# A change to a kernel

A Trainium2 kernel in Tile. Each change is traced through the code before it is run; then its result is given, and at the end why.

## The inputs

From the reference program:

~~~python
kernel_name = 'mk_gnn_preln_d1_gnn_r8_e6f850'
def setup_inputs(seed: int=0):
    np.random.seed(seed)
    _w = jnp.asarray
    def _rec_inputs():
        import jax
        import jax.numpy as jnp
        _gk = jax.random.key(seed)
        x = -0.000202 + 1 * jax.random.normal(jax.random.fold_in(_gk, 1), (12500, 128), jnp.float32)
        _s = jax.random.randint(jax.random.fold_in(_gk, 2), (200000,), 0, 12500, jnp.int32)
        _d = jax.random.randint(jax.random.fold_in(_gk, 3), (200000,), 0, 12500, jnp.int32)
        _loop = jnp.arange(12500, dtype=jnp.int32)
        src = jnp.concatenate([_s, _d, _loop])
        dst = jnp.concatenate([_d, _s, _loop])
        _o = jnp.argsort(dst, stable=True)
        src = src[_o]
        dst = dst[_o]
        edge_attr_20 = -8.62073e-06 + 0.999901 * jax.random.normal(jax.random.fold_in(_gk, 12), (412500, 20), jnp.float32)
        edge_weight = jax.random.uniform(jax.random.fold_in(_gk, 13), (412500,), jnp.float32, 0.0, 0.999999)
        return (x, src, dst, edge_attr_20, edge_weight)
    x, src, dst, edge_attr_20, edge_weight = _rec_inputs()
    def _L0_gnn_setup():
        import jax, jax.numpy as jnp
        import numpy as np
        N_ATOMS = 6250
        N_EDGES = 200000
        N_ATOM_BASIS = 128
        N_RBF = 20
        N_FILTERS = 128
        LOG2 = 0.6931471805599453
        def ssp(x):
            return jax.nn.softplus(x) - LOG2
        key = jax.random.key(seed)
        ks = jax.random.split(key, 16)
        x = jax.random.normal(ks[0], (N_ATOMS, N_ATOM_BASIS), dtype=jnp.float32)
        f_ij = jax.random.normal(ks[1], (N_EDGES, N_RBF), dtype=jnp.float32)
        rcut_ij = jax.random.uniform(ks[2], (N_EDGES,), dtype=jnp.float32)
        idx_i = jnp.sort(jax.random.randint(ks[3], (N_EDGES,), 0, N_ATOMS))
        idx_j = jax.random.randint(ks[4], (N_EDGES,), 0, N_ATOMS)
        s = lambda fi: 1.0 / np.sqrt(fi)
        W_in2f = jax.random.normal(ks[5], (N_ATOM_BASIS, N_FILTERS), dtype=jnp.float32) * s(N_ATOM_BASIS)
        W_f1 = jax.random.normal(ks[6], (N_RBF, N_FILTERS), dtype=jnp.float32) * s(N_RBF)
        b_f1 = jnp.zeros((N_FILTERS,), dtype=jnp.float32)
        W_f2 = jax.random.normal(ks[7], (N_FILTERS, N_FILTERS), dtype=jnp.float32) * s(N_FILTERS)
        b_f2 = jnp.zeros((N_FILTERS,), dtype=jnp.float32)
        W_o1 = jax.random.normal(ks[8], (N_FILTERS, N_ATOM_BASIS), dtype=jnp.float32) * s(N_FILTERS)
        b_o1 = jnp.zeros((N_ATOM_BASIS,), dtype=jnp.float32)
        W_o2 = jax.random.normal(ks[9], (N_ATOM_BASIS, N_ATOM_BASIS), dtype=jnp.float32) * s(N_ATOM_BASIS)
        b_o2 = jnp.zeros((N_ATOM_BASIS,), dtype=jnp.float32)
        return {'x': x, 'f_ij': f_ij, 'rcut_ij': rcut_ij, 'idx_i': idx_i, 'idx_j': idx_j, 'W_in2f': W_in2f, 'W_f1': W_f1, 'b_f1': b_f1, 'W_f2': W_f2, 'b_f2': b_f2, 'W_o1': W_o1, 'b_o1': b_o1, 'W_o2': W_o2, 'b_o2': b_o2}
    _L0_gnn_all = _L0_gnn_setup()
    _L0_gnn_in = {k: v for k, v in _L0_gnn_all.items() if k in ('W_in2f', 'W_f1', 'b_f1', 'W_f2', 'b_f2', 'W_o1', 'b_o1', 'W_o2', 'b_o2')}
    del _L0_gnn_all
    return {'x': x, 'src': src, 'dst': dst, 'edge_attr_20': edge_attr_20, 'edge_weight': edge_weight, 'L0_gnn_W_in2f': _L0_gnn_in['W_in2f'], 'L0_gnn_W_f1': _L0_gnn_in['W_f1'], 'L0_gnn_b_f1': _L0_gnn_in['b_f1'], 'L0_gnn_W_f2': _L0_gnn_in['W_f2'], 'L0_gnn_b_f2': _L0_gnn_in['b_f2'], 'L0_gnn_W_o1': _L0_gnn_in['W_o1'], 'L0_gnn_b_o1': _L0_gnn_in['b_o1'], 'L0_gnn_W_o2': _L0_gnn_in['W_o2'], 'L0_gnn_b_o2': _L0_gnn_in['b_o2']}
~~~

## The kernel

This version passes the check below. Parts that the changes do not touch are left out, as marked.

~~~python
from contextlib import ExitStack
import concourse.bass as bass
import concourse.tile as tile
from concourse import mybir
from concourse.ap import dram_disjoint_views
from concourse.masks import make_identity
from concourse._compat import with_exitstack
F32 = mybir.dt.float32
BF16 = mybir.dt.bfloat16
F16 = mybir.dt.float16
I32 = mybir.dt.int32
AF = mybir.ActivationFunctionType
ALU = mybir.AluOpType
PSUM = bass.MemoryType.PSUM
P = 128
TG = 16
CH = 512
NCHUNK = TG * P // CH
QT = CH // P
SEGS = (64, 56, 32, 24, 14, 12)
RW = P + 1
VIEWS = 16
BG = 8
ZR = 8
ZN = 4
WR = 32
UT = 6
BIG = float(1 << 11)
EPS = 1e-5
FIRST = 64
NEAR = 2 * P
def ceil_div(a, b):
    return -(-a // b)
@with_exitstack
def gnn_kernel(
# ... lines 36 to 52 left out
    out: bass.AP,
    n_edges: int,
):
    nc = tc.nc
    N, D = x.shape
    NG, _, RBF, _ = f_t.shape
    NT = NG * TG
    assert D == P and src_t.shape == (P, NT)
    NTILE = ceil_div(N, P)
    SUMT = ceil_div(N + P, P)
    parts = next(n for n in range(3, SUMT + 1) if SUMT % n == 0)
    const = ctx.enter_context(tc.tile_pool(name="const", bufs=1))
    NBLK = NTILE
    NFLAG = 6 * len(SEGS) + 9
    QB = QT * NBLK
    assert sum(SEGS) == NG
    NCH = ceil_div(n_edges, CH)
    class Segment:
        def __init__(self, k):
            self.g0 = sum(SEGS[:k])
            self.c0 = self.g0 * NCHUNK
            self.c1 = min((self.g0 + SEGS[k]) * NCHUNK, NCH)
            own = [c * CH * N // n_edges for c in (self.c0, self.c1)]
            self.b0 = max(0, own[0] - P // 2) // (P * BG) * BG
            self.b1 = min(NBLK, ceil_div(own[1] + P // 2, P * BG) * BG)
            mean = (SEGS[k] * TG * P - (own[1] - own[0])) / QT * P / N
            self.T = int(ceil_div(2 * (2 * mean + 4 * (2 * mean) ** 0.5), P))
            def low(m):
                return max(0, int(m - 5 * m ** 0.5)) // ZR * ZR
            self.low = low(mean)
            self.low_last = low(mean * (N % P or P) / P)
            self.rows = self.row(NBLK)
            self.table = tc.dram_tile([self.rows, RW], F32, name=f"slots{k}")
            self.views = dram_disjoint_views(self.table[:, :], VIEWS + 1)
            self.clears = []
            self.cleared = self.c0 + (self.c1 - self.c0) // 2 if k == 0 else self.c0
        def tiles(self, b):
            return self.T + (self.b0 <= b < self.b1)
        def row(self, b):
            return (b * self.T + min(max(b - self.b0, 0), self.b1 - self.b0)) * P
    def sbuf(name, shape, dtype=F32):
        return const.tile(shape, dtype, name=name)
    def spread(t, n):
        return t[:, None, :].to_broadcast([t.shape[0], n, P])
    QN = QT * P
    NQ = ceil_div(N, QN)
    NC = NG * NCHUNK
    NPART = ceil_div(NC, P)
    WP = 3 * WR
# ... lines 102 to 112 left out
    win, wf1, wf2, wo1, wo2 = (sbuf(n, [P, P]) for n in ("win", "wf1", "wf2", "wo1", "wo2"))
    bf1, nbf1, bo1 = (sbuf(n, [P, 1]) for n in ("bf1", "nbf1", "bo1"))
    bf2, bo2 = (sbuf(n, [P, P]) for n in ("bf2", "bo2"))
    before = sbuf("before", [P, P])
# ... lines 117 to 119 left out
    flag = sbuf("flag", [1, 1], I32)
    after = sbuf("after", [P, P], F16)
# ... lines 122 to 127 left out
    bad = sbuf("bad", [1, NFLAG])
# ... lines 129 to 133 left out
    segs = [Segment(k) for k in range(len(SEGS))]
    ln = ctx.enter_context(tc.tile_pool(name="ln", bufs=2))
    state = ctx.enter_context(tc.tile_pool(name="state", bufs=1))
    early_room = state.tile([P, NTILE * P], F32, name="early_room", tag="agg")
# ... lines 138 to 144 left out
    def early_row(k):
        return early_room[0:1, rows_at + k * NC:rows_at + (k + 1) * NC]
    first = early_row(0).bitcast(I32)
    base, last_w, strays, kept_in = (early_row(k) for k in range(1, 5))
    def load_x(q):
        n = min(QT, NTILE - q * QT)
        full = min(n, N // P - q * QT)
        xb = ln.tile([P, QT, P], F32, name="xb")
        if full < n:
            nc.vector.memset(xb[:, full:n, :], 0.0)
            nc.sync.dma_start(xb[:N % P, full, :], x[q * QN + full * P:N, :])
        if full:
            nc.sync.dma_start(xb[:, :full, :], x[q * QN:q * QN + full * P, :]
                              .rearrange("(c p) f -> p c f", p=P))
        return xb
    def first_load(i):
        h = heads[i]
        nc.sync.dma_start(first[:, h], dst_c[h, 0:1].rearrange("c o -> o c"))
    def bounds(i):
        h = heads[i]
        c0 = h.start
        while c0 < h.stop:
            t = table_of[c0]
            c1 = next((c for c in range(c0, h.stop) if table_of[c] != t), h.stop)
            nc.gpsimd.memset(base[:, c0:c1], float(tables[t][0]))
            nc.gpsimd.memset(last_w[:, c0:c1], float(tables[t][1] - WR))
            c0 = c1
    def shift(i):
        h = heads[i]
        nc.vector.tensor_sub(strays[:, h], first[:, h], base[:, h])
        nc.vector.tensor_scalar(kept_in[:, h], strays[:, h], 0.0, None, op0=ALU.max)
        nc.vector.tensor_tensor(kept_in[:, h], kept_in[:, h], last_w[:, h], op=ALU.min)
        nc.vector.tensor_copy(shifts[i], kept_in[:, h])
        nc.vector.tensor_tensor(strays[:, h], strays[:, h], kept_in[:, h], op=ALU.not_equal)
        nc.vector.tensor_reduce(bad[:, NFLAG - 1 - i:NFLAG - i], strays[:, h],
                                axis=mybir.AxisListType.X, op=ALU.max)
    def part_load(k):
        c0, n = parts_c[k]
        nc.sync.dma_start(dc[k][:n, :], dst_c[c0:c0 + n, :])
    def relative(k):
        n = parts_c[k][1]
        d0 = ln.tile([P, 1], F32, name="d0")
        nc.vector.tensor_copy(d0[:n, :], dc[k][:n, 0:1])
        nc.vector.tensor_scalar(rel[:n, k, :], dc[k][:n, :], d0[:n, :], None, op0=ALU.subtract)
    def rel_store(k):
        c0, n = parts_c[k]
        nc.sync.dma_start(rel_d[c0:c0 + n, :], rel[:n, k, :])
    def ranges(psum):
        ends = ln.tile([P, 2, NPART], F32, name="ends", bufs=1)
# ... lines 194 to 200 left out
        worst = ln.tile([P, 1], F32, name="worst_rel", bufs=1)
        nc.vector.tensor_reduce(worst, ends, axis=mybir.AxisListType.XY, op=ALU.max)
        nbad = psum.tile([P, QT, P], F32, name="nbad", tag="acc")[:1, 0, :1]
        nc.tensor.matmul(nbad, worst, ones, start=True, stop=True)
# ... lines 205 to 243 left out
        nc.vector.scalar_tensor_tensor(after, ident, BIG, after, op0=ALU.mult, op1=ALU.add)
        nc.vector.tensor_scalar(rest_of, after, -1.0, 1.0, op0=ALU.mult, op1=ALU.add)
    def biases(psum):
        nc.vector.tensor_scalar(nbf1, bf1, -1.0, None, op0=ALU.mult)
        left = ln.tile([1, P], F32, name="bf2_left", bufs=1)
        b12 = psum.tile([P, QT, P], F32, name="b12", tag="acc")[0:1, 0, :]
        nc.tensor.matmul(b12, bf1, wf2, start=True, stop=True)
        nc.vector.tensor_add(left, b12, bf2[0:1, :])
        for k in range(3):
            part = ln.tile([1, P], BF16, name="bf2_part", bufs=3)
            nc.vector.tensor_copy(part, left)
            if k < 2:
                nc.vector.tensor_sub(left, left, part)
            nc.sync.dma_start(bf2_p[k:k + 1, :], part)
    def late_loads():
        nc.sync.dma_start(wo1, w_o1)
        nc.sync.dma_start(wo2, w_o2)
        nc.sync.dma_start(bo1, b_o1[:, None])
        nc.sync.dma_start(bo2, b_o2[None, :].to_broadcast([P, P]))
    early = {}
    def make_h(q, psum):
        n = min(QT, NTILE - q * QT)
        xb = early.pop(q, None)
        if xb is None:
            xb = load_x(q)
            for _ in range(3):
                yield
        st = ln.tile([P, QT, 6], F32, name="st")
        mv = ln.tile([P, QT, 2], F32, name="mv")
# ... lines 273 to 275 left out
        rs = ln.tile([P, QT], F32, name="rs")
        nc.scalar.activation(rs[:, :n], mv[:, :n, 1], AF.Ln, bias=eps)
        nc.scalar.activation(rs[:, :n], rs[:, :n], AF.Exp, scale=-0.5)
        yield
        ve = ln.tile([P, QT], F32, name="ve")
        nc.vector.tensor_scalar(ve[:, :n], mv[:, :n, 1], EPS, -0.5, op0=ALU.add, op1=ALU.mult)
        r2 = ln.tile([P, QT], F32, name="r2")
        nc.vector.tensor_mul(r2[:, :n], rs[:, :n], rs[:, :n])
        nc.vector.tensor_mul(r2[:, :n], r2[:, :n], ve[:, :n])
        nc.vector.scalar_tensor_tensor(rs[:, :n], r2[:, :n], 1.5, rs[:, :n],
                                       op0=ALU.add, op1=ALU.mult)
        for i in range(n):
            nc.vector.tensor_scalar(xb[:, i, :], xb[:, i, :], mv[:, i, 0:1], rs[:, i:i + 1],
                                    op0=ALU.subtract, op1=ALU.mult)
        yield
        xps = psum.tile([P, QT, P], F32, name="xps", tag="acc")
        for i in range(n):
            nc.tensor.transpose(xps[:, i, :], xb[:, i, :], ident)
        xT = ln.tile([P, QT, P], F32, name="xT")
        nc.scalar.activation(xT[:, :n, :], xps[:, :n, :], AF.Relu)
        yield
        hps = psum.tile([P, QT, P], F32, name="hps", tag="acc")
        for i in range(n):
            nc.tensor.matmul(hps[:, i, :], xT[:, i, :], win, start=True, stop=True)
        hb = ln.tile([P, QT, 3, P], BF16, name="hb")
        nc.scalar.activation(hb[:, :n, 0, :], hps[:, :n, :], AF.Copy)
        yield
        left = ln.tile([P, QT, P], F32, name="left")
        nc.vector.tensor_sub(left[:, :n, :], hps[:, :n, :], hb[:, :n, 0, :])
        nc.scalar.activation(hb[:, :n, 1, :], left[:, :n, :], AF.Copy)
        yield
        nc.vector.tensor_sub(hb[:, :n, 2, :], left[:, :n, :], hb[:, :n, 1, :])
        for (b, rows), table in zip(tables, h3_t):
            lo = max(0, b - q * QN) // P
            hi = min(n, (b + rows - q * QN) // P)
            if lo < hi:
                r = q * QN + lo * P - b
                nc.sync.dma_start(
                    table[r:r + (hi - lo) * P, :].rearrange("(c p) f -> p c f", p=P),
                    hb[:, lo:hi, :, :].rearrange("p c k f -> p c (k f)"))
                if b + rows == QN:
                    yield
            if q == NQ - 1:
                for r in range(NTILE * P - b, rows, P):
                    if r >= 0:
                        nc.sync.dma_start(table[r:r + P, :], none)
        nc.sync.dma_start(
            h3[q * QN:q * QN + n * P, :].rearrange("(c p) f -> p c f", p=P),
            hb[:, :n, :, :].rearrange("p c k f -> p c (k f)"))
        yield
    def softplus_parts(a, r, z, bias):
        nc.scalar.activation(a, z, AF.Abs, bias=bias)
        nc.scalar.activation(r, z, AF.Relu, bias=bias)
    def softplus_end(a, r):
        nc.scalar.activation(a, a, AF.Exp, scale=-1.0)
        nc.scalar.activation(a, a, AF.Ln, bias=half, scale=0.5)
        nc.vector.tensor_add(r, r, a)
    def finish(t0, n, sT, edge, quad, psum):
        n0 = t0 * P
        full = min(n, N // P - t0)
        rest = N - n0 - full * P if full < n else 0
        xo = quad.tile([P, QT, P], F32, name="xo")
        pieces = []
        if full:
            pieces.append((P, slice(0, full), slice(n0, n0 + full * P)))
        if rest:
            pieces.append((rest, slice(full, n), slice(n0 + full * P, N)))
        for p, cs, rows in pieces:
            nc.scalar.dma_start(xo[:p, cs, :], x[rows, :].rearrange("(c p) f -> p c f", p=p))
        z = psum.tile([P, 2, CH], F32, name="z_out", tag="z")[:, 0, :n * P]
        nc.tensor.matmul(z, wo1, sT, start=True, stop=True)
        a = edge.tile([P, QT, P], F32, name="a_out")
        r = edge.tile([P, QT, P], F32, name="r_out")
        a_n = a[:, :n, :].rearrange("p c f -> p (c f)")
        r_n = r[:, :n, :].rearrange("p c f -> p (c f)")
        softplus_parts(a_n, r_n, z, bo1)
        softplus_end(a_n, r_n)
        v = psum.tile([P, QT, P], F32, name="v_out", tag="v", bufs=3)
        for i in range(n):
            nc.tensor.matmul(v[:, i, :], r[:, i, :], wo2, start=True, stop=True)
        for p, cs, rows in pieces:
            xi = xo[:p, cs, :]
            nc.vector.tensor_add(xi, xi, spread(bo2[:p, :], xi.shape[1]))
            nc.vector.tensor_add(xi, xi, v[:p, cs, :])
            nc.sync.dma_start(out[rows, :].rearrange("(c p) f -> p c f", p=p), xi)
    def anyway(edge, quad, psum):
        none = edge.tile([P, SUMT // parts * P], F32, name="none", bufs=1)
        nc.vector.memset(none, 0.0)
        rows = sums[:, :].rearrange("(p a c) f -> a p (c f)", p=P, a=parts)
        for a in range(parts):
            nc.sync.dma_start(rows[a], none)
        with tc.For_i(0, NG, 1) as g:
            f = edge.tile([P, CH], F32, name="f")
            for j in range(NCHUNK):
                nc.sync.dma_start(f[32 * j:32 * j + RBF, :],
                                  f_t[bass.ds(g, 1), j].rearrange("b k n -> k (b n)"))
            ends = []
            for name, t in (("src", src_t), ("dst", dst_t)):
                e = edge.tile([P, TG], I32, name=name)
                nc.sync.dma_start(e, t[:, bass.ds(g * TG, TG)])
                ends.append(e)
            rcut = edge.tile([P, TG], F32, name="rcut")
            nc.sync.dma_start(rcut, rcut_t[:, bass.ds(g * TG, TG)])
            src = edge.tile([P, TG], F32, name="src_f")
            nc.vector.tensor_copy(src, ends[0])
            a = edge.tile([P, NCHUNK, CH], F32, name="a")
            r = edge.tile([P, NCHUNK, CH], F32, name="r")
            for c in range(NCHUNK):
                z = psum.tile([P, 2, CH], F32, name="z")[:, 0, :]
                nc.tensor.matmul(z, wf1[32 * c:32 * c + RBF, :], f[32 * c:32 * c + RBF, :],
                                 start=True, stop=True)
                softplus_parts(a[:, c, :], r[:, c, :], z, bf1)
            softplus_end(a, r)
            count = edge.tile([P, TG], F32, name="count")
            other = edge.tile([P, TG], F32, name="other")
            row = edge.tile([P, TG], I32, name="row")
            for t in range(TG):
                c, i = divmod(t, QT)
                nodes = psum.tile([P, P], F32, name="nodes")
                nc.tensor.transpose(nodes, src[:, t:t + 1].to_broadcast([P, P]), ident)
                same = quad.tile([P, P], F32, name="same")
                nc.vector.tensor_scalar(same, nodes, src[:, t:t + 1], rcut[:, t:t + 1],
                                        op0=ALU.is_equal, op1=ALU.mult)
                mark = quad.tile([P, P], F32, name="mark")
# ... lines 400 to 403 left out
                nc.vector.tensor_scalar(other[:, one], src[:, one], -1.0, spare,
                                        op0=ALU.mult, op1=ALU.add)
                nc.vector.scalar_tensor_tensor(other[:, one], count[:, one], 0.0, other[:, one],
                                               op0=ALU.is_gt, op1=ALU.mult)
                nc.vector.tensor_add(row[:, one], other[:, one], src[:, one])
                near = quad.tile([P, 3, P], BF16, name="near")
                nc.gpsimd.indirect_dma_start(
                    out=near.rearrange("p k f -> p (k f)"), out_offset=None, in_=h3[:, :],
                    in_offset=bass.IndirectOffsetOnAxis(ap=ends[1][:, one], axis=0))
                v = psum.tile([P, P], F32, name="v", bufs=3)
                nc.tensor.matmul(v, r[:, c, i * P:(i + 1) * P], wf2, start=True, stop=True)
                hg = quad.tile([P, P], F32, name="hg")
                nc.vector.tensor_add(hg, near[:, 1, :], near[:, 2, :])
                nc.vector.tensor_add(hg, hg, near[:, 0, :])
                m = quad.tile([P, P], F32, name="m")
                nc.vector.tensor_add(m, v, bf2)
                nc.vector.tensor_mul(m, m, hg)
                acc = psum.tile([P, P], F32, name="acc")
                nc.tensor.matmul(acc, same, m, start=True, stop=True)
                o = quad.tile([P, P], F32, name="o")
                nc.scalar.activation(o, acc, AF.Copy)
                nc.gpsimd.indirect_dma_start(
                    out=sums[:, :], out_offset=bass.IndirectOffsetOnAxis(ap=row[:, one], axis=0),
                    in_=o, in_offset=None, compute_op=ALU.add)
        for t0 in range(0, NTILE, QT):
            n = min(QT, NTILE - t0)
            o = quad.tile([P, QT, P], F32, name="s_out")
            nc.sync.dma_start(o[:, :n, :], sums[t0 * P:(t0 + n) * P, :].rearrange("(c p) f -> p c f", p=P))
            tps = psum.tile([P, QT, P], F32, name="t_out", tag="nodes")
            for i in range(n):
                nc.tensor.transpose(tps[:, i, :], o[:, i, :], ident)
            sT = quad.tile([P, QT, P], F32, name="sT")
            nc.scalar.activation(sT[:, :n, :], tps[:, :n, :], AF.Copy)
            finish(t0, n, sT[:, :n, :].rearrange("p c f -> p (c f)"), edge, quad, psum)
    with tc.tile_pool(name="edge", bufs=2) as edge, tc.tile_pool(
        name="quad", bufs=3
    ) as quad, tc.tile_pool(name="psum", bufs=1, space=PSUM) as psum, tc.tile_pool(name="state_ps", bufs=1, space=PSUM) as state_ps:
        NB = 2
        SB = 8
        kept = {}
        free = state_ps.tile([P, CH], F32, name="free")[:, :QB]
        free_v = free.rearrange("p (t b) -> p t b", b=NBLK)
        count_ps = state_ps.tile([P, P], F32, name="count_ps")
        def clear(seg):
            todo = []
            def put(b, e, low):
                half = seg.tiles(b) * P // 2
                v = seg.views[VIEWS][seg.row(b):seg.row(e), :].rearrange(
                    "(r c) f -> r (c f)", c=half)
                for q in range(0, 2 * (e - b), P):
                    n = min(P, 2 * (e - b) - q)
                    for r in range(low, half - low, ZN * ZR):
                        w = min(ZN * ZR, half - low - r)
                        todo.append((
                            v[q:q + n, r * RW:(r + w) * RW].rearrange("r (k f) -> r k f", f=ZR * RW),
                            zero[:n, None, :].to_broadcast([n, w // ZR, ZR * RW])))
            full = (NBLK - 1) // BG * BG
            for b, e in ((0, seg.b0), (seg.b0, min(seg.b1, full)), (seg.b1, full)):
                if b < e:
                    put(b, e, seg.low)
            for b in range(full, NBLK):
                low = seg.low if b < NBLK - 1 else seg.low_last
                half = seg.tiles(b) * P // 2
                n = (half - 2 * low) // ZR
                for r in range(2):
                    r0 = seg.row(b) + r * half + low
                    todo.append((seg.views[VIEWS][r0:r0 + n * ZR, :]
                                 .rearrange("(q c) f -> q (c f)", c=ZR), zero[:n, :]))
            return todo
        class Group:
            def __init__(self, g):
                self.g = g
                self.seg = next(s for s in segs if s.g0 * NCHUNK <= g * NCHUNK < s.c1)
                self.n = min(NCHUNK, NCH - g * NCHUNK)
                if g % NB == 0:
                    f = edge.tile([P, NB, CH], F32, name="f")
                    for j in range(NCHUNK):
                        nc.sync.dma_start(f[32 * j:32 * j + RBF, :, :],
                                          f_t[g:g + NB, j].rearrange("b k n -> k b n"))
                    kept["f"] = f
                self.f = kept["f"][:, g % NB, :]
                i = g - self.seg.g0
                if i % SB == 0:
                    w = min(SB, ceil_div(self.seg.c1, NCHUNK) - g) * TG
                    cols = slice(g * TG, g * TG + w)
                    src_i = edge.tile([P, SB * TG], I32, name="src_i")
                    nc.sync.dma_start(src_i[:, :w], src_t[:, cols])
                    rcut = edge.tile([P, SB * TG], F32, name="rcut")
                    nc.sync.dma_start(rcut[:, :w], rcut_t[:, cols])
                    kept["cols"] = [w, src_i, rcut]
                self.cols = kept["cols"]
                self.at = slice(i % SB * TG, (i % SB + 1) * TG)
                if g == 0:
                    rel_store(0)
                self.rel = edge.tile([WP, NCHUNK, CH], BF16, name="rel", bufs=4)
# ... lines 499 to 503 left out
            def rows(self, c):
                k = self.g * NCHUNK + c
                t = table_of[k]
                i = int(k >= FIRST)
                at = k - heads[i].start
                self.near[c] = edge.tile([WP, P], BF16, name="near", bufs=8)
                start = nc.sync.value_load(shifts[i][0:1, at:at + 1], min_val=0,
                                           max_val=tables[t][1] - WR)
                nc.sync.dma_start(self.near[c], h3_t[t][bass.ds(start, WR), :]
                                  .rearrange("r (k f) -> (r k) f", f=P))
            def columns(self):
                if len(self.cols) == 3:
                    w, src_i, _ = self.cols
                    part = edge.tile([P, SB * TG], I32, name="part")
                    nc.vector.tensor_scalar(part[:, :w], src_i[:, :w], 7, None,
                                            op0=ALU.logical_shift_right)
                    blk = edge.tile([P, SB * TG], F32, name="blk")
# ... lines 521 to 523 left out
                    place = edge.tile([P, SB * TG], F32, name="place")
                    nc.vector.tensor_copy(place[:, :w], src_i[:, :w])
                    seg = self.seg
                    row = edge.tile([P, 2, SB * TG], F32, name="row_of")
# ... lines 528 to 536 left out
                    start = edge.tile([P, SB * TG], F32, name="start")
# ... lines 538 to 548 left out
            def hidden(self, c):
                z = psum.tile([P, 2, CH], F32, name="z")
                for k in range(2):
                    rows = slice(32 * (c + k), 32 * (c + k) + RBF)
                    nc.tensor.matmul(z[:, k, :], wf1[rows, :], self.f[rows, :],
                                     start=True, stop=True)
                a = quad.tile([P, 2, CH], F32, name="a", bufs=2)
                nc.scalar.activation(a, z, AF.Abs, bias=bf1)
                nc.scalar.activation(a, a, AF.Exp, scale=-1.0)
                self.pair[c] = z, a
            def hidden_log(self, c):
                _, a = self.pair[c]
                nc.scalar.activation(a, a, AF.Ln, bias=half, scale=0.5)
            def hidden_end(self, c):
                z, a = self.pair[c]
                r = quad.tile([P, 2, CH], F32, name="r")
                nc.vector.scalar_tensor_tensor(r, z, nbf1, a, op0=ALU.max, op1=ALU.add)
                self.pair[c] = r
            def blocks(self, c):
                inb = quad.tile([P, QT, NBLK], F16, name="inb")
                nc.vector.tensor_tensor(
                    inb, count_ps[:, None, :NBLK].to_broadcast([P, QT, NBLK]),
                    self.blk[:, c * QT:(c + 1) * QT, None].to_broadcast([P, QT, NBLK]),
                    op=ALU.is_equal)
                self.inb[c] = inb.rearrange("p t b -> p (t b)")
            def rank(self, c):
                seg = self.seg
                if c == 0:
                    self.top = edge.tile([P, TG], F32, name="top")
                    self.slot = edge.tile([P, TG], I32, name="slot", bufs=4)
# ... lines 579 to 614 left out
            def pass_on(self):
                nc.tensor.matmul(free, rest_of, kept["inb"], start=False, stop=False,
                                 skip_group_check=True)
            def used(self):
                used = state.tile([1, QT, NBLK], F32, name="used")
                nc.vector.tensor_copy(used.rearrange("p t b -> p (t b)"), free[0:1, :])
                return used
            def limit(self, k, op, bound, used):
                ext = state.tile([1, 1], F32, name="ext")
                nc.vector.tensor_reduce(ext, used, axis=mybir.AxisListType.XY,
                                        op=ALU.max if op == ALU.is_gt else ALU.min)
                nc.vector.tensor_scalar(bad[:, k:k + 1], ext, float(bound), None, op0=op)
            def window(self, c):
                at = quad.tile([WP, CH], BF16, name="at")
                nc.vector.tensor_tensor(at, self.rel[:, c, :], prow, op=ALU.is_equal)
                self.pick = at
            def picked(self, c, at):
                ps = psum.tile([P, QT, P], F32, name="picked", tag="v", bufs=3)
                near = self.near.pop(c)
                for i in range(QT):
                    nc.tensor.matmul(ps[:, i, :], at[:, i * P:(i + 1) * P], near,
                                     start=True, stop=True)
                hg = quad.tile([P, QT, P], F32, name="hg", bufs=2)
                for i in range(QT):
                    j = c * QT + i
                    nc.scalar.activation(hg[:, i, :], ps[:, i, :], AF.Copy,
                                         scale=self.rcut[:, j:j + 1])
                return hg
            def value(self, c):
                v = psum.tile([P, QT, P], F32, name="v", bufs=3)
                nc.tensor.matmul(v.rearrange("p t f -> p (t f)"), ones_b[:3, :], spread(bf2_p, QT),
                                 start=True, stop=False, skip_group_check=True)
                r = self.pair[c // 2 * 2][:, c % 2, :]
                for i in range(QT):
                    nc.tensor.matmul(v[:, i, :], r[:, i * P:(i + 1) * P], wf2,
                                     start=False, stop=True, skip_group_check=True)
                return v
            def message(self, c, v, hg):
                if c % 2 == 0:
                    kept["o"] = quad.tile([P, 2 * QT, RW], F32, name="o", bufs=4)
                    w = min(2, self.n - c) * QT
                    nc.vector.tensor_copy(kept["o"][:, :w, P], self.place[:, c * QT:c * QT + w])
                o = kept["o"][:, c % 2 * QT:(c % 2 + 1) * QT, :]
                nc.vector.tensor_mul(o[:, :, :P], v, hg)
                views = self.seg.views
                for i in range(QT):
                    j = c * QT + i
                    put = nc.gpsimd.indirect_dma_start(
                        out=views[j % VIEWS],
                        out_offset=bass.IndirectOffsetOnAxis(ap=self.slot[:, j:j + 1], axis=0),
                        in_=o[:, i, :],
                        in_offset=None,
                    )
                    if i == 0 and self.g * NCHUNK + c == self.seg.cleared:
                        for name in self.seg.clears:
                            tc.add_manual_dep(
                                put.ins, name,
                                mybir.DependencyInfo(mybir.DependencyClass.Sync,
                                                     mybir.DependencyReason.DATA),
                                reason="cleared slots")
        class Collect:
            def __init__(self, seg):
                self.seg = seg
                self.units = []
                b = 0
                while b < NBLK:
                    T = seg.tiles(b)
                    n = next(n for n in (4, 2, 1) if n == 1 or n * T <= UT and b % n == 0
                             and b + n <= NBLK and seg.tiles(b + n - 1) == T)
                    k = ceil_div(T, UT)
                    cuts = [T * i // k for i in range(k + 1)]
                    self.units += [(b, n, t0, t1 - t0) for t0, t1 in zip(cuts, cuts[1:])]
                    b += n
                self.m, self.to, self.acc, self.done, self.kept = {}, {}, {}, [], []
            def load(self, u):
                if u >= len(self.units):
                    return
                b, nb, t0, nt = self.units[u]
                T, r = self.seg.tiles(b), self.seg.row(b)
                m = edge.tile([P, UT, RW], F32, name="m", bufs=5)
                nc.sync.dma_start(
                    m[:, :nb * nt, :].rearrange("p (b t) f -> p b (t f)", b=nb),
                    self.seg.table[r:r + nb * T * P, :]
                    .rearrange("(b p t) f -> p b t f", p=P, t=T)[:, :, t0:t0 + nt, :]
                    .rearrange("p b t f -> p b (t f)"))
                self.m[u] = m
            def compare(self, u):
                _, nb, _, nt = self.units[u]
                n = nb * nt
                to = edge.tile([P, UT, P], F32, name="to", bufs=3)
                nc.vector.tensor_tensor(to[:, :n, :], count_ps[:, None, :].to_broadcast([P, n, P]),
                                        self.m[u][:, :n, P:].to_broadcast([P, n, P]),
                                        op=ALU.is_equal)
                self.to[u] = to
            def add(self, u):
                b0, nb, t0, nt = self.units[u]
                m, to = self.m.pop(u), self.to.pop(u)
                for j in range(nb * nt):
                    b, t = b0 + j // nt, t0 + j % nt
                    i = b % QT
                    if i == 0 and t == 0:
                        self.acc[b // QT] = psum.tile([P, QT, P], F32, name="acc")
                    nc.tensor.matmul(self.acc[b // QT][:, i, :], m[:, j, :P], to[:, j, :],
                                     start=t == 0, stop=t == self.seg.tiles(b) - 1)
                    if t == self.seg.tiles(b) - 1 and (i == QT - 1 or b == NBLK - 1):
                        self.done.append(b)
                        self.keep()
            def keep(self):
                for b in self.done:
                    b0 = b // QT * QT
                    acc = self.acc.pop(b // QT)
                    if "agg" not in kept:
                        kept["agg"] = state.tile([P, NBLK, P], F32, name="agg")
                    sums_b = kept["agg"][:, b0:b + 1, :]
                    if self.seg is segs[0]:
                        nc.scalar.activation(sums_b, acc[:, :b + 1 - b0, :], AF.Copy)
                    else:
                        nc.vector.tensor_add(sums_b, sums_b, acc[:, :b + 1 - b0, :])
                    self.kept.append((b0, b + 1 - b0, sums_b.rearrange("p c f -> p (c f)")))
                self.done = []
        groups = {}
        LG, LW, LR, LZ = 12, 6, 6, 4
        def of(k):
            return groups[k // NCHUNK], k % NCHUNK
        hgs, ats, vs = {}, {}, {}
        summed = []
        def step(k, units=()):
            def has(j):
                return 0 <= j < NCH
            j = k + LG
            if has(j) and j % NCHUNK == 0:
                groups[j // NCHUNK] = Group(j // NCHUNK)
            if has(k + LW):
                g, c = of(k + LW)
                g.rows(c)
            for c, u in units:
                c.load(u + AHEAD)
            j = k + LR + 1
            if has(j):
                g, c = of(j)
                if c == 0:
                    g.columns()
                g.blocks(c)
            j = k + LZ - 2
            if has(j) and j % 2 == 0:
                g, c = of(j)
                g.hidden_end(c)
            if has(k + 2):
                g, c = of(k + 2)
                g.window(c)
                ats[k + 2] = g.pick
            if has(k):
                g, c = of(k)
                g.message(c, vs.pop(k), hgs.pop(k))
            if has(k + 1):
                g, c = of(k + 1)
                vs[k + 1] = g.value(c)
            if has(k + 1):
                g, c = of(k + 1)
                hgs[k + 1] = g.picked(c, ats.pop(k + 1))
            for c, u in units:
                c.compare(u)
            j = k + LR
            if has(j):
                g, c = of(j)
                g.rank(c)
            j = k + LZ
            if has(j) and j % 2 == 0:
                g, c = of(j)
                g.hidden(c)
            j = k + LZ - 1
            if has(j) and j % 2 == 0:
                g, c = of(j)
                g.hidden_log(c)
            for c, u in units:
                if summed:
                    summed[0].add(summed[1])
                summed[:] = c, u
            j = k + LR
            if has(j):
                g, c = of(j)
                g.rank_end(c)
        zeros = {}
        units = {}
        collects = [Collect(seg) for seg in segs]
        AHEAD = 3
        seg = segs[0]
        todo = clear(seg)
        for i, d in enumerate(todo):
            zeros.setdefault(i * (seg.cleared - 20) // len(todo), []).append((seg, d))
        todo = clear(segs[1])
        for i, d in enumerate(todo):
            zeros.setdefault(seg.cleared + i * (seg.c1 - 10 - seg.cleared) // len(todo),
                             []).append((segs[1], d))
        todo = [(seg, d) for seg in segs[2:] for d in clear(seg)]
        for i, d in enumerate(todo):
            zeros.setdefault(segs[0].cleared + i * (segs[2].c0 - 10 - segs[0].cleared)
                             // len(todo), []).append(d)
        at = [seg.c1 + 9 for seg in segs[:-1]]
        work = [sum(seg.tiles(b) for b in range(NBLK)) for seg in segs[:-1]]
        end = NCH + 6
        rate = {}
        while len(rate) < len(at):
            n = len(at) - len(rate)
            j = max(range(n), key=lambda j: sum(work[j:n]) / (end - at[j]))
            for i in range(j, n):
                rate[i] = sum(work[j:n]) / (end - at[j])
            end = at[j]
        pos = 0.0
        for i, c in enumerate(collects[:-1]):
            for u, (_, nb, _, nt) in enumerate(c.units):
                pos = max(pos, at[i])
                units.setdefault(int(pos), []).append((c, u))
                pos += nb * nt / rate[i]
        def rest():
            first_load(1)
            part_load(1)
            late_loads()
            for _ in range(3):
                yield
            shift(1)
            for k in range(1, NPART):
                relative(k)
                if k + 1 < NPART:
                    part_load(k + 1)
                yield
                yield
                rel_store(k)
                for _ in range(4):
                    yield
            yield from ranges(psum)
        def side():
            h = []
            for i in range(1000):
                if i % 9 == 0 and 2 + i // 9 < NQ:
                    h.append(make_h(2 + i // 9, psum))
                if i == 5:
                    h.append(rest())
                for m in list(h):
                    if next(m, 1):
                        h.remove(m)
                if not h and i > 5:
                    return
                yield
        with tc.manual_schedule():
            constants()
            nc.scalar.activation(count_ps, places, AF.Copy)
            h = [make_h(q, psum) for q in range(2)]
            next(h[0])
            relative(0)
            shift(0)
            next(h[0])
            next(h[0])
            aside = side()
            start = {-9: (1, 0), -7: (2, 0), -6: (0, 1), -5: (1, 1)}
            start |= {k: (0, 1) for k in range(-4, 1)}
            for k in range(-LG, max(NCH, max(units) + 1)):
                for seg, d in zeros.get(k, ()):
                    seg.clears.append(nc.sync.dma_start(*d).ins.name)
                now = units.get(k, ())
                for c, u in now:
                    if u == 0:
                        for i in range(AHEAD):
                            c.load(i)
                step(k, now)
                if k == -LG:
                    early[1] = load_x(1)
                for m, n in zip(h, start.get(k, (0, 0))):
                    for _ in range(n):
                        next(m, None)
                if k == -6:
                    biases(psum)
                if k >= 0:
                    next(aside, None)
            summed[0].add(summed[1])
        last = collects[-1]
        for u in range(len(last.units)):
            last.load(u)
            last.compare(u)
            last.add(u)
            for done in last.kept:
                finish(*done, edge, quad, psum)
            last.kept = []
        worst = state.tile([1, 1], F32, name="worst")
        nc.vector.tensor_reduce(worst, bad, axis=mybir.AxisListType.X, op=ALU.max)
        nc.vector.tensor_copy(flag, worst)
    missed = nc.values_load(flag[0:1, 0:1], min_val=0, max_val=P)
    with tc.If(missed > 0):
        with tc.tile_pool(name="any_e", bufs=2) as edge, tc.tile_pool(
            name="any_q", bufs=2
        ) as quad, tc.tile_pool(name="any_ps", bufs=1, space=PSUM) as psum:
            anyway(edge, quad, psum)
_WEIGHTS = ["W_in2f", "W_f1", "b_f1", "W_f2", "b_f2", "W_o1", "b_o1", "W_o2", "b_o2"]
def kernel(**inputs):
    import numpy as np
# ... lines 910 to 916 left out
    def padded(a, spread=0):
        more = np.arange(pad, dtype=a.dtype) * spread % x.shape[0]
        return np.concatenate([np.asarray(a), more.astype(a.dtype)])
    def by_partition(a):
        return np.ascontiguousarray(a.reshape(-1, P).T)
    dst = np.pad(np.asarray(inputs["dst"]), (0, pad), mode="edge")
    f_t = np.pad(edge_attr, ((0, pad), (0, 0)))
    f_t = f_t.reshape(-1, NCHUNK, CH, n_rbf).transpose(0, 1, 3, 2)
    arrays = {
        "x": x,
        "src_t": by_partition(padded(inputs["src"], P)),
        "dst_t": by_partition(dst),
        "dst_c": dst.reshape(-1, CH),
        "rcut_t": by_partition(padded(inputs["edge_weight"])),
        "f_t": np.ascontiguousarray(f_t),
# ... lines 932 to 935 left out
    args = [
        nc.dram_tensor(f"in_{k}", a.shape, mybir.dt.from_np(a.dtype), kind="ExternalInput").ap()
        for k, a in arrays.items()
    ]
    args.append(nc.dram_tensor("out_0", x.shape, F32, kind="ExternalOutput").ap())
    with tile.TileContext(nc) as tc:
        gnn_kernel(tc, *args, n_edges)
    r = run_bass_kernel_spmd(nc, [{f"in_{k}": a for k, a in arrays.items()}], core_ids=[0])
    return r.results[0]["out_0"]
~~~

## The check

Each version is built for the chip and then run in the instruction-level simulator with its race detector on. The run must end, and the outputs must be finite and agree with the reference within bounds. A version can fail by a data race, a semaphore race, a deadlock, NaN or inf, wrong values, a read of memory that it has not written, or a refusal by the build. The simulator fills memory that was never written with NaN and refuses most reads of bytes that still belong to an earlier tile. Tile gives a tile its slot at its first write; tiles of one tag take their slots in the order in which the code first writes them, while other ready work may be reordered; a deadlock over slots is found when the kernel is built. The race detector takes semaphore waits and drains, with what follows from them, as order. Queue order serves between TensorE's matmuls and transposes, except in the row-tile case below; on another engine it does not order a compute instruction's write after an earlier compute instruction's read, whatever the distance. It also counts as data races, when nothing orders them, two engines on one PSUM bank and 32-partition quadrant, reads included; two matmuls from different row tiles of one tiling mode into one bank and quadrant; and two Pool instructions in which different Q7 cores both read or both write the same 16 partitions, the cores being counted from each operand's start partition. A wait on an engine's compute instruction covers its earlier compute instructions. Most reads of SBUF or PSUM bytes last written under another tensor's name are refused, padding included.

## Change 1, to the kernel above

~~~diff
--- before.py
+++ after.py
@@ -17,12 +17,12 @@
 CH = 512
 NCHUNK = TG * P // CH
 QT = CH // P
-SEGS = (64, 56, 32, 24, 14, 12)
+SEGS = (68, 52, 30, 14, 14, 8, 8, 8)
 RW = P + 1
 VIEWS = 16
 BG = 8
 ZR = 8
-ZN = 4
+ZN = 1
 WR = 32
 UT = 6
 BIG = float(1 << 11)
@@ -327,35 +327,43 @@
         nc.scalar.activation(a, z, AF.Abs, bias=bias)
         nc.scalar.activation(r, z, AF.Relu, bias=bias)
     def softplus_end(a, r):
+        softplus_logs(a)
+        nc.vector.tensor_add(r, r, a)
+    def softplus_logs(a):
         nc.scalar.activation(a, a, AF.Exp, scale=-1.0)
         nc.scalar.activation(a, a, AF.Ln, bias=half, scale=0.5)
-        nc.vector.tensor_add(r, r, a)
-    def finish(t0, n, sT, edge, quad, psum):
+    def finish(t0, n, sT, quad, psum):
         n0 = t0 * P
         full = min(n, N // P - t0)
         rest = N - n0 - full * P if full < n else 0
-        xo = quad.tile([P, QT, P], F32, name="xo")
+        xo = quad.tile([P, QT, P], F32, name="xo", bufs=6)
         pieces = []
         if full:
             pieces.append((P, slice(0, full), slice(n0, n0 + full * P)))
         if rest:
             pieces.append((rest, slice(full, n), slice(n0 + full * P, N)))
         for p, cs, rows in pieces:
-            nc.scalar.dma_start(xo[:p, cs, :], x[rows, :].rearrange("(c p) f -> p c f", p=p))
-        z = psum.tile([P, 2, CH], F32, name="z_out", tag="z")[:, 0, :n * P]
-        nc.tensor.matmul(z, wo1, sT, start=True, stop=True)
-        a = edge.tile([P, QT, P], F32, name="a_out")
-        r = edge.tile([P, QT, P], F32, name="r_out")
-        a_n = a[:, :n, :].rearrange("p c f -> p (c f)")
-        r_n = r[:, :n, :].rearrange("p c f -> p (c f)")
-        softplus_parts(a_n, r_n, z, bo1)
-        softplus_end(a_n, r_n)
-        v = psum.tile([P, QT, P], F32, name="v_out", tag="v", bufs=3)
-        for i in range(n):
-            nc.tensor.matmul(v[:, i, :], r[:, i, :], wo2, start=True, stop=True)
+            nc.sync.dma_start(xo[:p, cs, :], x[rows, :].rearrange("(c p) f -> p c f", p=p))
+        yield
         for p, cs, rows in pieces:
             xi = xo[:p, cs, :]
             nc.vector.tensor_add(xi, xi, spread(bo2[:p, :], xi.shape[1]))
+        yield
+        z = psum.tile([P, 2, CH], F32, name="z_out", tag="z")[:, 0, :n * P]
+        nc.tensor.matmul(z, wo1, sT, start=True, stop=True)
+        a_n = quad.tile([P, 2, CH], F32, name="a_out", tag="a", bufs=2)[:, 0, :n * P]
+        r_n = quad.tile([P, 2, CH], F32, name="r_out", tag="r", bufs=3)[:, 0, :n * P]
+        softplus_parts(a_n, r_n, z, bo1)
+        softplus_logs(a_n)
+        yield
+        nc.vector.tensor_add(r_n, r_n, a_n)
+        yield
+        v = psum.tile([P, QT, P], F32, name="v_out", tag="v", bufs=3)
+        for i in range(n):
+            nc.tensor.matmul(v[:, i, :], r_n[:, i * P:(i + 1) * P], wo2, start=True, stop=True)
+        yield
+        for p, cs, rows in pieces:
+            xi = xo[:p, cs, :]
             nc.vector.tensor_add(xi, xi, v[:p, cs, :])
             nc.sync.dma_start(out[rows, :].rearrange("(c p) f -> p c f", p=p), xi)
     def anyway(edge, quad, psum):
@@ -434,7 +442,8 @@
                 nc.tensor.transpose(tps[:, i, :], o[:, i, :], ident)
             sT = quad.tile([P, QT, P], F32, name="sT")
             nc.scalar.activation(sT[:, :n, :], tps[:, :n, :], AF.Copy)
-            finish(t0, n, sT[:, :n, :].rearrange("p c f -> p (c f)"), edge, quad, psum)
+            for _ in finish(t0, n, sT[:, :n, :].rearrange("p c f -> p (c f)"), quad, psum):
+                pass
     with tc.tile_pool(name="edge", bufs=2) as edge, tc.tile_pool(
         name="quad", bufs=3
     ) as quad, tc.tile_pool(name="psum", bufs=1, space=PSUM) as psum, tc.tile_pool(name="state_ps", bufs=1, space=PSUM) as state_ps:
@@ -718,7 +727,10 @@
                                      start=t == 0, stop=t == self.seg.tiles(b) - 1)
                     if t == self.seg.tiles(b) - 1 and (i == QT - 1 or b == NBLK - 1):
                         self.done.append(b)
-                        self.keep()
+            def ends(self, u):
+                b0, nb, t0, nt = self.units[u]
+                b = b0 + nb - 1
+                return t0 + nt == self.seg.tiles(b) and (b % QT == QT - 1 or b == NBLK - 1)
             def keep(self):
                 for b in self.done:
                     b0 = b // QT * QT
@@ -766,6 +778,8 @@
             if has(k):
                 g, c = of(k)
                 g.message(c, vs.pop(k), hgs.pop(k))
+            if summed:
+                summed[0].keep()
             if has(k + 1):
                 g, c = of(k + 1)
                 vs[k + 1] = g.value(c)
@@ -798,18 +812,16 @@
         units = {}
         collects = [Collect(seg) for seg in segs]
         AHEAD = 3
-        seg = segs[0]
-        todo = clear(seg)
-        for i, d in enumerate(todo):
-            zeros.setdefault(i * (seg.cleared - 20) // len(todo), []).append((seg, d))
-        todo = clear(segs[1])
-        for i, d in enumerate(todo):
-            zeros.setdefault(seg.cleared + i * (seg.c1 - 10 - seg.cleared) // len(todo),
-                             []).append((segs[1], d))
-        todo = [(seg, d) for seg in segs[2:] for d in clear(seg)]
-        for i, d in enumerate(todo):
-            zeros.setdefault(segs[0].cleared + i * (segs[2].c0 - 10 - segs[0].cleared)
-                             // len(todo), []).append(d)
+        clears = [(seg, d) for seg in segs for d in clear(seg)]
+        due = [seg.cleared - 20 if seg is segs[0] else seg.c0 - 10 for seg in segs]
+        todo = [sum(seg is s for s, _ in clears) for seg in segs]
+        t0, i = 0, 0
+        while i < len(segs):
+            j = max(range(i, len(segs)), key=lambda j: sum(todo[i:j + 1]) / (due[j] - t0))
+            n = sum(todo[i:j + 1])
+            for m in range(n):
+                zeros.setdefault(t0 + m * (due[j] - t0) // n, []).append(clears.pop(0))
+            t0, i = due[j], j + 1
         at = [seg.c1 + 9 for seg in segs[:-1]]
         work = [sum(seg.tiles(b) for b in range(NBLK)) for seg in segs[:-1]]
         end = NCH + 6
@@ -821,11 +833,24 @@
                 rate[i] = sum(work[j:n]) / (end - at[j])
             end = at[j]
         pos = 0.0
+        todo = []
         for i, c in enumerate(collects[:-1]):
             for u, (_, nb, _, nt) in enumerate(c.units):
                 pos = max(pos, at[i])
-                units.setdefault(int(pos), []).append((c, u))
+                todo.append((int(pos), c, u))
                 pos += nb * nt / rate[i]
+        i, k = 0, todo[0][0]
+        units[k] = [todo[0][1:]]
+        while i < len(todo):
+            k += 1
+            while i < len(todo) and todo[i][0] < k:
+                if i + 1 < len(todo):
+                    units.setdefault(k, []).append(todo[i + 1][1:])
+                else:
+                    units.setdefault(k, [])
+                i += 1
+                if todo[i - 1][1].ends(todo[i - 1][2]):
+                    break
         def rest():
             first_load(1)
             part_load(1)
@@ -887,17 +912,47 @@
                 if k >= 0:
                     next(aside, None)
             summed[0].add(summed[1])
-        last = collects[-1]
-        for u in range(len(last.units)):
-            last.load(u)
-            last.compare(u)
-            last.add(u)
-            for done in last.kept:
-                finish(*done, edge, quad, psum)
-            last.kept = []
-        worst = state.tile([1, 1], F32, name="worst")
-        nc.vector.tensor_reduce(worst, bad, axis=mybir.AxisListType.X, op=ALU.max)
-        nc.vector.tensor_copy(flag, worst)
+            summed[0].keep()
+            worst = state.tile([1, 1], F32, name="worst")
+            nc.vector.tensor_reduce(worst, bad, axis=mybir.AxisListType.X, op=ALU.max)
+            nc.vector.tensor_copy(flag, worst)
+            last = collects[-1]
+            outs = []
+            for b in range(0, NBLK, QT):
+                n = min(QT, NBLK - b)
+                sT = kept["agg"][:, b:b + n, :].rearrange("p c f -> p (c f)")
+                outs.append(finish(b, n, sT, quad, psum))
+            def go(q):
+                if 0 <= q < NQ:
+                    next(outs[q], None)
+            go(0)
+            go(1)
+            for u in range(AHEAD):
+                last.load(u)
+            go(0)
+            last.compare(0)
+            q = 0
+            for u in range(len(last.units)):
+                last.load(u + AHEAD)
+                if u + 1 < len(last.units):
+                    last.compare(u + 1)
+                if last.kept:
+                    last.kept = []
+                    go(q - 4)
+                last.add(u)
+                if last.done:
+                    last.keep()
+                    go(q + 2)
+                    go(q + 1)
+                    go(q - 1)
+                    go(q - 2)
+                    go(q - 3)
+                    q += 1
+            for q in range(NQ, NQ + 5):
+                go(q - 4)
+                go(q - 1)
+                go(q - 2)
+                go(q - 3)
     missed = nc.values_load(flag[0:1, 0:1], min_val=0, max_val=P)
     with tc.If(missed > 0):
         with tc.tile_pool(name="any_e", bufs=2) as edge, tc.tile_pool(
~~~

### Trace

1. The diff, in order:
   - `SEGS` goes from 6 to 8 entries, which changes the segment tables, `NFLAG` and the `Collect` count.
   - `ZN` goes from 4 to 1, so clear DMAs are smaller and more numerous.
   - `softplus_end` is split.
   - `finish` becomes a generator: `xo` gets 6 slots, `a_out`/`r_out` move to quad tags `a`/`r`, and the x loads move to the SP queue.
   - `anyway` drains that generator.
   - `Collect.add` no longer calls `keep`, and `ends` is new.
   - `step` calls `summed[0].keep()` after the message.
   - The clear schedule and the unit schedule are rewritten.
   - The tail after the main loop is a software pipeline inside `manual_schedule`.

2. Segments. 68+52+30+14+14+8+8+8 = 202, and the old list also gives 202, so `assert sum(SEGS) == NG` holds. `NCH` = ceil(412500/512) = 806. For an 8-group segment, `mean` ≈ (16384−496)/4·128/12500 = 40.7, so 2·mean = 81.3. `T` = ceil(2·(81.3+36.1)/128) = 2, a value the old list did not reach (12 groups gave 3). Half a block then holds 128 slots against 81.3 expected. `low` = int(40.7−31.9)//8·8 = 8, and `low_last` = 0. With `T`=2 (3 in own blocks), the `Collect` units use n=2, which is 4 or 6 tiles within `UT`=6. `b0` and `b1` are multiples of 8 (or `b1` is 98), so pairs do not straddle. An overflow would raise a `bad` flag; those lines in `rank` are partly left out.

3. Does `ZN`=1 break a clear shape? For `T`=2, `range(8, 120, 8)` gives w=8 and `w // ZR` = 1, a [n,1,ZR·RW] broadcast. For segment 0, `T`=13 and low=248: the own blocks have half 896 and range(248,648,8) has 50 steps; the rest have half 832 and 42 steps. With the four tail clears that makes 96 in all. Every w is a whole multiple of `ZR`, so the shapes agree.

4. Are all clears emitted before the put that depends on them? `due` is 136−20=116 for segment 0, then `c0`−10: 262, 470, 590, 646, 702, 734, 766. Keys `t0 + m * (due[j] - t0) // n` stay below `due[j]`. Choosing the steepest prefix means that each earlier segment in the group finishes before its own due step. The put at chunk `seg.cleared` is issued later and takes `add_manual_dep` on every name in `seg.clears`. `clears.pop(0)` yields (seg, d), which matches `for seg, d in zeros.get(k, ())`. That closes it.

5. PSUM and slots. The tags stay z (2 banks), acc (1), v (3), `free` and `count_ps`: 8 banks. In SBUF, `a_out` and `r_out` leave edge (2 tags × 2 slots × 2 KiB = 8 KiB), and `xo` adds 3 × 2 KiB. The total shrinks by about 2 KiB.

6. `acc` has one slot. Can a new quad's first matmul be issued before the old quad is evacuated? `add` at the quad's end only appends to `done`; `keep` runs in the next `step`, before any `add`. The unit loop stops after a unit whose `ends` is true: `if todo[i - 1][1].ends(todo[i - 1][2]): break`. The unit appended at k is `todo[i+1]`, and its processing adds `todo[i]` through `summed`. So at most one quad ends per step and it is the last add of that step. Inside one collect (b=3, then b=4), step k adds the unit ending b=3, and step k+1 keeps it before adding the next. No cycle of slots arises there.

7. Which collect does that `keep` belong to where segments meet? Take collect A = `collects[0]` and B = `collects[1]`. When A's last unit has position below k, `units[k]` receives (B, 0). In step k:
   - `summed[0].keep()` runs first with `summed` = (A, last); A's unit is not yet added, so `A.done` is empty.
   - The loop then does `summed[0].add(summed[1])`, which finishes b=97 and gives `A.done` = [97] with `A.acc[24]` pending.
   - `summed[:] = c, u` then sets `summed` to (B, 0).

   In step k+1, `summed[0].keep()` is `B.keep()`, whose `done` is empty. Does anything call `A.keep()` later? The calls are `summed[0].keep()` in `step`, the one after the main loop and `last.keep()`. None names A again, because `todo` runs through the collects in order. In the old code `add` called `self.keep()` itself, so A's block was kept at once; that call is the removed one.

8. What does the lost evacuation leave? Quad 24 is blocks 96 and 97. Collects 0 to 5 all lose it, each being followed by another collect in `todo`. Collect 6 does not: its last unit is added by the `summed[0].add(summed[1])` after the loop, and the new `summed[0].keep()` there serves it. For segment 0, `keep` is the only initial writer of `agg`: `nc.scalar.activation(sums_b, ..., AF.Copy)`. Blocks 0 to 95 are written that way, but `agg[:, 96:98, :]` never is.

9. The first reader of those columns is collect 6's keep: `nc.vector.tensor_add(sums_b, sums_b, acc[:, :b + 1 - b0, :])` with b0=96, b=97. It reads `agg[:, 96:98, :]`, 256 fp32 columns, 49152 to 50175 bytes into each partition's slot. No instruction has written them under the name `agg`. The slot was earlier `early_room` (same tag, `bufs=1`), so the bytes are either that tile's or were never written; the layout of `early_room` is partly left out. Both cases are a read of memory that this tile never wrote. The order is fixed by the program, so it is certain on every schedule.

10. Could the tail fail earlier, at build time? At the end of quad q the live `xo` tiles are q−3 to q+2, six of six, because q−4 reached its store stage first (`go(q - 4)` on the following unit). `a` has q−1 and q−2 live in two slots; `r` has q−1, q−2 and q−3 in three. `z` is consumed by the Abs and Relu of the same stage, and `v` is read one stage later. At q=NQ+3=28, `go(24)` runs the last store. Stage 3 for quad q−1 follows `last.keep()` of that quad. No circular wait appears.

11. Is B's early first load a hazard? (B, 0) is issued one step after A's last position. At about 6 tiles per step that lies within a step or so of `at` = `c1`+9, and the last message is issued at step `c1`−1. The reads therefore follow the writes in program order.

12. Weighing. The clears, slots, shapes and tail close. The `keep` through `summed[0]` misses the last quad of collects 0 to 5, so `agg` columns for blocks 96 and 97 are uninitialised when collect 6 adds to them. The read itself should come before any NaN or wrong value reaches the output; if it were let through, NaN or missing sums in rows 12288 to 12499 would follow. The forecast is a refused read of unwritten or foreign bytes.

Verdict before the run: it reads memory that it has not written, or goes out of bounds (chance of passing: 4 in 100).

### Result

The version read memory that it had not written, or went out of bounds.

~~~text
RuntimeError: Attempt to read data for sbuf tensor agg_18285 (id: 2271) accessed memory that's uninitialized
~~~

## Trying a fix

Steps 7 to 9 found it: `agg_18285` (id 2271) in the message is the `agg` tile whose blocks 96 and 97 no `keep` wrote. Every collect with pending blocks must be kept in the next step, so the call in `step`, before any `add`, has to visit all of them.

~~~diff
--- before.py
+++ after.py
@@ -779,6 +779,6 @@
                 g, c = of(k)
                 g.message(c, vs.pop(k), hgs.pop(k))
-            if summed:
-                summed[0].keep()
+            for collect in collects:
+                collect.keep()
             if has(k + 1):
                 g, c = of(k + 1)
~~~

A boundary collect's blocks 96 and 97 are now kept one step after their last `add`, before the next collect's first matmul takes the single `acc` slot. An empty `done` emits nothing, and the call after the loop still serves collect 6. The new wait on `acc` matches the one between quads, so no cycle is expected. No space is added. The remaining risk is a fault in the tail or in the smaller segments, which the refused read hid. Chance of passing: 85 in 100.

The patched version passed the check.

The run confirms that the handover was the only fault the check refused; the patched version was not run on a chip. The patch cures it: each collect's last quad is evacuated before the next `add` takes `acc`, in the place the change chose. Calls on an empty `done` emit no instruction, so no part of the change is given up. The `keep` after the main loop needs no mending.

## Why change 1 failed

By the check's rule, a VectorE `tensor_add`'s read of SBUF bytes that were never written is refused. Before the change `add` called `self.keep()` itself, so the collect that finished a quad also evacuated it, and collect 0's copy into `agg` came before any later collect's `tensor_add` onto the same blocks.

By the code a chip would be harmed too (not run): output rows 12288 to 12499 would take stale bytes and lack the sums of collects 0 to 5.

The trace in hindsight. Step 7 decided it, by following `summed` across the handover from A to B; steps 8 and 9 carried it to the first reader. Recounted and standing: T = 2 and low = 8 for 8 groups, 96 clears for segment 0, due steps 116 to 766, 8 PSUM banks, bytes 49152 to 50175, and the last store at q = 28.

Step 9 left open whether the bytes were the earlier tile's or never written, since the `early_room` lines are partly left out; the message says uninitialized. Step 2 left the overflow flags to partly omitted lines. The patched version keeps the clears, slots and tail that steps 3 to 6, 10 and 11 closed, so their doubts are settled for the simulator only. The trace named no second fault, and the run of the patched version showed none.

To carry over. When an evacuation is moved out of the method that completes the work and deferred to a later step, check that the variable used to find the owner still names it then, above all at the last item before one owner hands over to the next.
